# A change to a kernel

A Trainium2 kernel in Tile. Each change is traced through the code before it is run; then its result is given, and at the end why.

## The inputs

From the reference program:

~~~python
kernel_name = 'mk_xattn_ffn_d4_seqx_r8_e91ff7'
~~~

The reference program's inputs, by name, type and shape:

~~~text
x: float32 [128, 64, 128]
ctx_1024: float32 [128, 64, 128]
mask_Bx1xSxS2_if1: int32 [128, 1, 64, 64]
mask_Bx1x1xS2_bk0: bool [128, 1, 1, 64]
mask_Bx1xSxS2_ik1: int32 [128, 1, 64, 64]
mask_BxSxS2_ik1: int32 [128, 64, 64]
L0_xattn_W_q: float32 [128, 128]
L0_xattn_b_q: float32 [128]
L0_xattn_W_k: float32 [128, 128]
L0_xattn_b_k: float32 [128]
L0_xattn_W_v: float32 [128, 128]
L0_xattn_b_v: float32 [128]
L0_xattn_W_o: float32 [128, 128]
L0_xattn_b_o: float32 [128]
L0_ffn_gate_w: float32 [128, 8]
L0_ffn_gate_b: float32 [8]
L0_ffn_expert_w: float32 [8, 128, 128]
L0_ffn_expert_b: float32 [8, 128]
L1_xattn_Wq: float32 [128, 128]
L1_xattn_Wk: float32 [128, 128]
L1_xattn_Wv: float32 [128, 128]
L1_xattn_Wo: float32 [128, 128]
L1_xattn_rel_bias: float32 [16, 32]
L1_ffn_gate_w: float32 [2, 128]
L1_ffn_w1: float32 [2, 128, 512]
L1_ffn_b1: float32 [2, 512]
L1_ffn_w2: float32 [2, 512, 128]
L1_ffn_b2: float32 [2, 128]
L1_ffn_sw1: float32 [128, 512]
L1_ffn_sb1: float32 [512]
L1_ffn_sw2: float32 [512, 128]
L1_ffn_sb2: float32 [128]
L2_xattn_Wq: float32 [128, 128]
L2_xattn_bq: float32 [128]
L2_xattn_Wk: float32 [128, 128]
L2_xattn_bk: float32 [128]
L2_xattn_Wv: float32 [128, 128]
L2_xattn_bv: float32 [128]
L2_xattn_Wo: float32 [128, 128]
L2_xattn_bo: float32 [128]
L2_ffn_router_w: float32 [7, 128]
L2_ffn_routing_bias: float32 [7]
L2_ffn_sw1: float32 [352, 128]
L2_ffn_sw2: float32 [128, 352]
L2_ffn_sw3: float32 [352, 128]
L2_ffn_ew1: float32 [7, 352, 128]
L2_ffn_ew2: float32 [7, 128, 352]
L2_ffn_ew3: float32 [7, 352, 128]
L3_xattn_gamma: float32 [128]
L3_xattn_beta: float32 [128]
L3_ffn_Wq: float32 [4, 128, 128]
L3_ffn_bq: float32 [4, 128]
L3_ffn_Wk: float32 [4, 128, 128]
L3_ffn_bk: float32 [4, 128]
L3_ffn_Wv: float32 [4, 128, 128]
L3_ffn_bv: float32 [4, 128]
L3_ffn_Wg1: float32 [128, 128]
L3_ffn_bg1: float32 [128]
L3_ffn_Wg2: float32 [128, 4]
L3_ffn_bg2: float32 [4]
L3_ffn_Wo: float32 [128, 128]
L3_ffn_bo: float32 [128]
~~~

## The kernel

This version passes the check below. Parts that the changes do not touch are left out, as marked.

~~~python
import math
from contextlib import ExitStack
import numpy as np
import concourse.bass as bass
import concourse.tile as tile
from concourse import mybir
from concourse.masks import make_identity
from concourse._compat import with_exitstack
F32 = mybir.dt.float32
I32 = mybir.dt.int32
U8 = mybir.dt.uint8
BF16 = mybir.dt.bfloat16
AF = mybir.ActivationFunctionType
ALU = mybir.AluOpType
AX = mybir.AxisListType
PSUM = bass.MemoryType.PSUM
P = 128
S = 64
D = 128
H = 16
DK = 8
NB = 128
NPAIR = NB // 2
TP = 4
NG = NPAIR // TP
GB = 2 * TP
GT = GB * S
VC = 96
EPS = 1e-5
NEG = -float(2**100)
# ... lines 31 to 33 left out
R_LEN = 1171
C_BQ0, C_BK0, C_BV0, C_BQ2, C_BK2, C_BG1, C_B1, C_LEN = 0, 1, 2, 3, 4, 5, 6, 18
M_L0, M_L1, M_L2, M_E0, M_L3, M_LEN = 0, 4, 8, 12, 20, 34
FW = 3072
# ... lines 38 to 50 stand in the diff
        self.slot = None
        self.uses = 0
        self.end = 0.0
        self.full, self.parts, self.readers = [], [], []
class Op:
    def __init__(self, durs, fn, pri, lat, mode, port):
        self.durs, self.fn, self.pri, self.lat, self.mode, self.port = durs, fn, pri, lat, mode, port
        self.eng = next(iter(durs)) if len(durs) == 1 else None
        self.deps, self.succ, self.res = set(), [], []
    def emit(self):
        return self.fn() if len(self.durs) == 1 else self.fn(self.eng)
class Plan:
# ... lines 63 to 74 stand in the diff
            deps.update(x.full)
            deps.update(x.parts)
        for x in w:
            deps.update(x.full)
            deps.update(x.parts)
            deps.update(x.readers)
        for x in p:
            deps.update(x.full)
            deps.update(x.readers)
        for x in r:
            x.readers.append(o)
        for x in w:
            x.full, x.parts, x.readers = [o], [], []
        for x in p:
            x.parts.append(o)
        deps.discard(o)
        for x in {id(x): x for x in (*r, *w, *p, *hold)}.values():
            if x.tag is not None:
                x.uses += 1
                o.res.append(x)
        self.ops.append(o)
        return o
    def order(self):
        ready = [[] for _ in range(5)]
        free = [0.0] * 5
        mode = None
# ... lines 101 to 111 left out
        while len(done) < len(self.ops):
            best = None
            for e in range(5):
                cands, lo = [], None
                for o in ready[e]:
# ... lines 117 to 136 left out
                            break
                        t = max(t, f[n - 1])
                    if t is None:
                        continue
# ... lines 141 to 147 stand in the diff
            assert best is not None, "no op can start"
            _, t, e, o = best
            for n in o.durs:
                ready[n].remove(o)
# ... lines 152 to 157 left out
            o.eng = e
            free[e] = t + o.durs[e]
            if e == PE:
                mode = o.mode
# ... lines 162 to 177 left out
def kernel_body(ctx: ExitStack, tc: tile.TileContext, a: dict, out: bass.AP):
    nc = tc.nc
    V, A, G, T, SY = nc.vector, nc.scalar, nc.gpsimd, nc.tensor, nc.sync
    const = ctx.enter_context(tc.tile_pool(name="const", bufs=1))
    psum = ctx.enter_context(tc.tile_pool(name="psum", bufs=1, space=PSUM))
    def bc(ap, axis, shape):
        return ap.unsqueeze(axis).to_broadcast(shape)
    def sb(name, shape, dt=F32):
        return const.tile(shape, dt, name=name)
    ident = sb("ident", [P, P])
    ones = sb("ones", [P, P])
    cst = sb("cst", [P, 8])
    cols = sb("cols", [P, C_LEN])
    rows = sb("rows", [P, R_LEN])
    mats = sb("mats", [P, M_L3, P])
    expb = sb("expb", [8, D])
# ... lines 194 to 233 stand in the diff
    vaugs = [sb(f"vaug{i}", [P, 2 * GB * VC + 8]) for i in range(2)]
    counts = {t: n for t, (n, _) in spec.items()}
    kinds["h"] = [hbig[:, i, :] for i in range(NH)]
    kinds["h3"], kinds["hx"] = kinds["h"][:6], kinds["h"][6:]
    kinds["h2"] = [hbig[:, i, :] for i in range(NH // 2, NH)]
    hflat = hbig.rearrange("p n c -> p (n c)")
    kinds["wt"] = [hflat[:, i * EW : (i + 1) * EW] for i in range(3)]
# ... lines 241 to 243 left out
    kinds["b"] = [psum.tile([P, GT], F32, name=f"b{i}") for i in range(4)]
    kinds["S"] = [psum.tile([P, 4, GT], F32, name="S")]
    kinds["kv"] = [None, None]
    kinds["turn"] = [None]
    for t in ("h", "h2", "h3", "hx", "wt", "gg", "mw", "b", "S", "kv", "turn"):
        counts[t] = len(kinds[t])
    plan = Plan(counts, 2)
    op = plan.op
    def tl(r):
        return kinds[r.tag][r.slot]
    def g4(ap):
        return ap.rearrange("p (t d) -> p t d", t=TP)
    def tok_major(ap, g, i):
        return ap[g * GB : (g + 1) * GB].rearrange("(t i) q k -> i q t k", i=2)[i]
    X = [Res() for _ in range(NG)]
# ... lines 259 to 266 stand in the diff
            SY.dma_start(out=d, in_=s_)
        return op(SP, 0.68 * n, fn, r=r, w=w, p=p, pri=pri, lat=lat, **kw)
    def mats_in(lo, hi):
        return a["mats"][lo:hi].rearrange("n p d -> p n d")
    def setup():
        make_identity(nc, ident)
# ... lines 273 to 278 stand in the diff
            G.memset(oaug[64:128, n + 8 : n + 16], 1.0)
    C = W["cst"]
    op(POOL, 2.0, setup, p=[C], pri=-9)
    for i in range(2):
        op(POOL, 2.0, lambda i=i: G.memset(kbds[i], 0.0), w=[KB[i]], pri=-8)
        op(DVE, 1.0, lambda i=i: V.memset(vaugs[i], 0.0), w=[VA[i]], pri=-8)
    dma(cst, a["cst"], p=[C], pri=-9)
    dma(cols, a["cols"], p=[C], pri=-9)
    dma(mats[:, M_L0:M_L1], mats_in(M_L0, M_L1), w=[W["m0"]], pri=-9, lat=4)
# ... lines 288 to 291 left out
    op(DVE, 0.3, scale_bq, r=[C], p=[W["bq"]], pri=-9)
# ... lines 293 to 298 left out
    dma(rows, a["rows"].partition_broadcast(P), w=[W["rows"]], pri=-1, lat=4)
    dma(mats[:, M_E0:M_L3], mats_in(M_E0, M_L3), w=[W["e0"]], pri=1, lat=5)
    dma(expb, a["expert_b"], p=[W["e0"]], pri=1)
    dma(gws, a["gws"], p=[W["misc"]], pri=1)
    dma(mats[:, M_L1:M_L2], mats_in(M_L1, M_L2), w=[W["m1"]], pri=9, lat=4)
    dma(fw[:, 0:1536], a["l1_w1"], p=[W["fw"]], pri=16, lat=6)
    dma(
        fw[:, 1536:3072].rearrange("p (c d) -> p c d", d=D),
        a["l1_w2"].rearrange("(c p) d -> p c d", p=P), p=[W["fw"]], pri=16, lat=6,
    )
# ... lines 309 to 317 stand in the diff
    op(DVE, 0.6, b2_row, w=[W["rows"]], pri=-4)
    pbv = Res("b")
    op(
        PE, 0.25,
        lambda: T.matmul(
            tl(pbv)[:, 0:D], lhsT=cols[:, C_BV0 : C_BV0 + 1].to_broadcast([P, P]), rhs=mats[:, M_L0 + 3, :],
            start=True, stop=True,
        ),
        r=[C, W["m0"]], w=[pbv], pri=-5, mode="f",
# ... lines 327 to 344 left out
        op(PE, 4.0, rel_mm, r=[relr, rbr], w=[pb], pri=40, mode="s")
# ... lines 346 to 353 left out
    def stats(g, pri, src=None, dst=None, R=None, M=None):
# ... lines 355 to 357 left out
        def fn():
            s_ = tl(st).rearrange("p (t k) -> p t k", t=TP)
            for t in range(TP):
                V.bn_stats(s_[:, t, :], y()[:, t, :])
            for t in range(TP):
                V.bn_aggr(m[:, g, t, :], s_[:, t, :])
        op(DVE, 1.15, fn, r=[X[g] if R is None else R, st], w=[MV[g] if M is None else M], pri=pri)
    def pow_rs(g, pri, m, dst, M, R):
        def fn():
            G.tensor_scalar(ve[:, g, :], m[:, g, :, 1], EPS, None, ALU.add)
            G.tensor_tensor(dst[:, g, :], ve[:, g, :], mhalf.to_broadcast([P, TP]), ALU.pow)
            if dst is rstd:
                G.tensor_scalar(ve[:, g, :], m[:, g, :, 0], -1.0, None, ALU.mult)
                G.tensor_tensor(nmr[:, g, :], ve[:, g, :], rstd[:, g, :], ALU.mult)
        op(POOL, 1.8 if dst is rstd else 1.3, fn, r=[M, C], w=[R], pri=pri)
    def ln_stats(g, pri):
        pow_rs(g, pri, mv, rstd, MV[g], RS[g])
    def ln_xn(g, pri, after=(), hold=(), tag="xn"):
        xn = Res(tag)
        def fn(e):
            y = g4(tl(xn))
            for t in range(TP):
                n = slice(t, t + 1)
                if e == ACT:
                    A.activation(
                        y[:, t, :], xg[g][:, t, :], AF.Identity, bias=nmr[:, g, n], scale=rstd[:, g, n]
                    )
                else:
                    V.tensor_scalar(
                        y[:, t, :], xg[g][:, t, :], mv[:, g, t, 0:1], rstd[:, g, n], ALU.subtract, ALU.mult
                    )
        op(
            ACT, 1.6, fn, r=[X[g], RS[g], MV[g]], w=[xn], hold=hold, pri=pri, after=after, alt=[(DVE, 1.3)], port=True
        )
        return xn
    def transpose4(src, dst, pri):
        b = Res("b")
        def fn():
            y = g4(tl(src))
            for t in range(TP):
                T.transpose(tl(b)[:, t * P : (t + 1) * P], y[:, t, :], ident)
        op(PE, 0.46, fn, r=[src, C], w=[b], hold=[dst], pri=pri, mode="f")
        return b
    def copy_out(b, dst, pri, scale=None):
        def fn(e):
            if e == DVE:
                V.tensor_scalar(tl(dst), tl(b), 1.0 if scale is None else scale, None, ALU.mult)
            elif scale is None:
                A.copy(tl(dst), tl(b))
            else:
                A.activation(tl(dst), tl(b), AF.Copy, scale=scale)
        op(ACT, 0.6, fn, r=[b], w=[dst], pri=pri, alt=[(DVE, 0.7)])
    def layer_norm(g, pri, tag, scale=None, after=(), hold=()):
        ln_stats(g, pri)
        xn = ln_xn(g, pri, after, hold)
        xnT = Res(tag)
# ... lines 414 to 428 left out
    def proj(w, wr, src, dst, pri, bias_=None, scale=1.0, extra=()):
# ... lines 430 to 434 left out
        def fn(e):
            if e == DVE:
                V.tensor_scalar(tl(dst), tl(b), scale, 0.0 if bias_ is None else bias_, ALU.mult, ALU.add)
            elif bias_ is None:
                A.activation(tl(dst), tl(b), AF.Copy, scale=scale)
            else:
                A.activation(tl(dst), tl(b), AF.Identity, bias=bias_, scale=scale)
        op(ACT, 0.69, fn, r=[b, W["bq"]], w=[dst], pri=pri, alt=[(DVE, 0.75)])
    def fill_kbd(k, kv, kb, pri):
        def fn():
            kbd = kbds[kv.slot]
            for t in range(4):
                SY.dma_start(
                    out=kbd.rearrange("(n t) e c -> t n e c", t=4)[t][:, t, :],
                    in_=tl(k).rearrange("(n t) c -> t n c", t=4)[t],
                )
        op(SP, 2.7, fn, r=[k, *KB], w=[kb], hold=[kv], pri=pri, lat=2.2)
# ... lines 452 to 454 left out
    def vproj(srcs, ws, wr, kv, va, pri, extra=()):
        b = Res("b")
        n = len(srcs)
        def fn():
            for bb in range(GB):
                for e in range(n):
                    for par in range(2):
                        T.matmul(
                            tl(b)[64 * par : 64 * par + 64, bb * 64 : bb * 64 + 64],
                            lhsT=tl(srcs[e])[:, bb * 64 : bb * 64 + 64],
                            rhs=ws[e][:, par * 64 : par * 64 + 64],
                            start=(e == 0),
                            stop=(e == n - 1),
                        )
# ... lines 469 to 476 left out
    def vproj_by_batch(src, w, wr, kv, va, pri, bias_off, extra=()):
        b = Res("b")
        def fn():
            for n in range(TP):
                for i in range(2):
                    bb = 2 * n + i
                    T.matmul(
                        tl(b)[64 * i : 64 * i + 64, n * P : (n + 1) * P],
                        lhsT=tl(src)[:, bb * 64 : bb * 64 + 64], rhs=w, start=True, stop=True,
                    )
        op(PE, 0.9, fn, r=[src, wr, *extra], w=[b], hold=[kv], pri=pri, mode="c")
# ... lines 488 to 500 left out
        op(DVE, 1.5, evac, r=[b, W["rows"], *VA], w=[va], hold=[kv], pri=pri)
    def scores(q, kv, kb, v, pri, keymask=None):
        sc = Res("S")
        def fn():
            ps, qT, kbd = tl(sc), tl(q), kbds[kv.slot]
            if keymask is not None:
                km = tl(keymask).bitcast(BF16).rearrange("p (b k) -> p b k", k=S)
                for i in range(2):
                    for r in range(4):
                        row = slice(32 * r, 32 * r + 1)
                        T.matmul(
                            ps[64 * i : 64 * i + 64, r, :],
                            lhsT=ones_bf[row, :],
                            rhs=bc(km[row, 4 * v + i : 4 * v + i + 3 : 2, :], 2, [1, 2, 4, S]),
                            start=True,
                            stop=False,
                        )
            for u in range(2):
                for i in range(2):
                    b = 4 * v + 2 * u + i
                    for r in range(4):
                        row = slice(32 * r, 32 * r + 32)
                        T.matmul(
                            ps[64 * i : 64 * i + 64, r, u * 256 : u * 256 + 256],
                            lhsT=qT[row, 64 * b : 64 * b + 64],
                            rhs=kbd[row, :, 64 * b : 64 * b + 64],
                            start=keymask is None,
                            stop=keymask is None or u == 1,
                        )
        extra = [] if keymask is None else [keymask, C]
        op(PE, 0.92 if keymask is None else 1.17, fn, r=[q, kb, *extra], w=[sc], hold=[kv], pri=pri, mode="s")
# ... lines 532 to 536 left out
    def maximum(s, pri, src=None):
        mxr = Res("mx")
        R = s if src is None else src
        def fn():
            y = tl(R) if src is None else tl(R).rearrange("p r c -> p (r c)")
            V.tensor_reduce(tl(mxr), heads(y), AX.X, ALU.max)
        op(DVE, 2.22, fn, r=[R], w=[mxr], pri=pri)
# ... lines 544 to 548 left out
        def fn():
            for c in range(4):
                h = slice(c * n, c * n + n)
                y = heads(tl(s))[:, h, :]
                G.tensor_tensor(y, y, bc(tl(mxr)[:, h], 2, [P, n, S]), ALU.subtract)
        op(POOL, 3.9, fn, r=[mxr], w=[s], pri=pri)
    def attend(s, kv, va, v, pri):
        po = Res("b", acc=True)
        for u in range(2):
            ps = []
            for p in range(2):
                b, pT = Res("b"), Res("p")
                def tr(u=u, p=p, b=b):
# ... lines 562 to 592 left out
        def fn():
            V.reciprocal(tl(ri), tl(po)[:, 256:512])
            V.tensor_tensor(tl(oT)[:, 256 * v : 256 * v + 256], tl(po)[:, 0:256], tl(ri), ALU.mult)
        op(DVE, 2.15, fn, r=[po, ri], p=[oT], pri=pri)
    def product(s, kv, va, v, oT, pri):
        po = (Res("b"), Res("b"))
        def fn():
            for u in range(2):
                for t in range(4):
                    for r in range(4):
                        for i in range(2):
                            w0 = ((2 * v + u) * 4 + r) * VC + 8 * ((0, 5, 8, 1)[t] + i)
                            c = ((2 * r + u) * 4 + t) * S
                            row = slice(64 * i, 64 * i + 64)
                            T.matmul(
                                tl(po[i])[32 * r : 32 * r + 32, u * S : (u + 1) * S],
                                lhsT=vaugs[kv.slot][row, w0 : w0 + 32],
                                rhs=tl(s)[row, c : c + S],
                                start=(t == 0),
                                stop=(t == 3),
                            )
        op(PE, 1.3, fn, r=[s, va], w=po, hold=[kv, oT], pri=pri, mode="w")
# ... lines 615 to 621 left out
    def out_proj(g, oT, wo, wr, pri, last=False):
        py = Res("b")
        def fn():
            for t in range(TP):
                T.matmul(
                    tl(py)[:, t * P : (t + 1) * P], lhsT=tl(oT)[:, t * P : (t + 1) * P], rhs=wo, start=True, stop=True
                )
        op(PE, 0.89, fn, r=[oT, wr], w=[py], pri=pri, mode="f")
# ... lines 630 to 640 left out
    mark = {}
    def attention(g, layer, pri):
        gate = mark.get((g, layer), mark.get("ahead", ()))
        c = load_ctxT(g, pri, gate)
        kv = Res("kv")
        kb, va = Res(), Res()
        W_ = W[f"m{layer}"]
        m0 = (M_L0, M_L1, M_L2)[layer]
# ... lines 649 to 657 left out
        _, xnT = layer_norm(g, pri, "xnT", after=(*c.full, *m.full, *m.parts), hold=[kv])
# ... lines 659 to 679 left out
        bq = None if layer == 1 else bqs[:, n : n + 1]
# ... lines 681 to 690 left out
        for v in range(2):
# ... lines 692 to 705 left out
            elif layer == 1:
                op(
                    DVE, 2.3,
                    lambda sc=sc, s=s: V.tensor_tensor(
# ... lines 710 to 736 left out
    def l0f(g, pri):
        _, xnT = layer_norm(g, pri, "fx")
        mark[(g, 1)] = (plan.ops[-1],)
        pg, gt = Res("b"), Res("gt")
        def gate():
# ... lines 742 to 746 left out
        op(PE, 0.9, gate, r=[xnT, W["misc"]], w=[pg], hold=[gt], pri=pri, mode="f")
        full = [P, TP, 8]
        def parts():
# ... lines 750 to 772 left out
        op(DVE, 0.6, g1, r=[W["rows"]], w=[gt, pg], pri=pri)
        op(ACT, 0.23, lambda: A.activation(raw(), raw(), AF.Exp), w=[pg], pri=pri)
        op(DVE, 1.65, g2, w=[gt, pg], pri=pri)
        pw, wT = Res("b"), Res("fm")
        def tr():
# ... lines 778 to 780 left out
        op(PE, 0.46, tr, r=[gt, C], w=[pw], hold=[wT], pri=pri, mode="f")
# ... lines 782 to 789 left out
        op(PE, 1.0, eb, r=[wT, W["e0"]], w=[pb], pri=pri, mode="f")
# ... lines 791 to 811 left out
    def l1f(g, pri):
        xn, xnT = layer_norm(g, pri, "fx")
        mark[(g, 2)] = (plan.ops[-1],)
        add_row(g, R_B20, pri)
        pg, gt = Res("b"), Res("gt")
        def gate():
# ... lines 818 to 822 left out
        op(PE, 0.9, gate, r=[xnT, W["misc"]], w=[pg], hold=[gt], pri=pri, mode="f")
# ... lines 824 to 829 left out
        op(DVE, 0.35, choose, r=[pg], w=[gt], pri=pri)
# ... lines 831 to 846 left out
        for idx, n in enumerate((8, 9, 10, 11, 4, 5, 6, 7, 0, 1, 2, 3)):
            src = (m0T, m1T, xnT)[n // 4]
# ... lines 849 to 864 left out
        py = Res("b", acc=True)
        for t in range(TP):
            def down(t=t):
                for n in range(12):
                    T.matmul(
                        tl(py)[:, t * P : (t + 1) * P], lhsT=tl(hs[n])[:, t * P : (t + 1) * P], rhs=w2f[:, n, :],
                        start=(n == 0), stop=(n == 11),
                    )
            op(PE, 2.76, down, r=[*hs.values(), W["fw"]], p=[py], pri=pri, mode="f")
        mark.setdefault("l1f", []).append(plan.ops[-1])
# ... lines 875 to 880 stand in the diff
            for t in range(TP):
                T.matmul(
# ... lines 883 to 989 stand in the diff
        for c in range(3):
            n = min(P, HID - c * P)
            pa, pc, sl, h = Res("b"), Res("b"), Res("fm"), Res("h2")
            hs.append(h)
            for ps, off in ((pa, 0), (pc, HID)):
                op(
                    PE, 0.855 * nt / 4,
                    lambda ps=ps, off=off, c=c, n=n: T.matmul(
                        tl(ps)[0:n, 0:m], lhsT=w()[:, off + c * P : off + c * P + n], rhs=tl(xT)[:, 0:m],
# ... lines 999 to 1014 left out
        py = Res("b", acc=True)
        for t in range(nt):
            def down(t=t):
                w2 = w()[:, 2 * HID : EW].rearrange("p (c d) -> p c d", d=D)
                for c in range(3):
                    n = min(P, HID - c * P)
                    T.matmul(
                        tl(py)[:, t * P : (t + 1) * P], lhsT=tl(hs[c])[0:n, t * P : (t + 1) * P],
                        rhs=w2[0:n, c, :], start=(c == 0), stop=(c == 2),
                    )
# ... lines 1025 to 1034 stand in the diff
                V.scalar_tensor_tensor(
# ... lines 1036 to 1065 stand in the diff
        yg = Res("k")
        for t in range(TP):
            n = TP * g + t
            op(
# ... lines 1070 to 1086 stand in the diff
        cv = Res("fx")
        for i in range(2):
            for n in range(2):
                b0 = g * GB + 4 * n + 2 * i
                dma(
# ... lines 1092 to 1095 left out
                    p=[cv], pri=pri, lat=3.0, after=mark["gate3"],
                )
        c = load_ctxT(g, pri, mark["gate3"])
        _, xnT = layer_norm(g, pri, "xnT", scale=1.0 / math.sqrt(D))
# ... lines 1100 to 1110 left out
        op(PE, 0.6, sc, r=[xnT, c], w=[b], hold=[s], pri=pri, mode="c")
        full = [P, TP, S]
# ... lines 1113 to 1127 left out
        def sums():
            V.tensor_reduce(tl(sm)[:, 0:TP], g4(tl(s)), AX.X, ALU.add)
            V.reciprocal(tl(sm)[:, 0:TP], tl(sm)[:, 0:TP])
        op(DVE, 0.6, sums, r=[s], w=[sm], pri=pri)
        pt, pT = Res("b"), Res("p")
        def tr():
            for n in range(2):
                T.transpose(tl(pt)[:, n * P : (n + 1) * P], tl(s)[:, n * P : (n + 1) * P], ident)
        op(PE, 0.23, tr, r=[s, C], w=[pt], hold=[pT], pri=pri, mode="f")
        op(ACT, 0.37, lambda: A.copy(tl(pT)[:, 0:256], tl(pt)[:, 0:256]), r=[pt], w=[pT], pri=pri)
        pos_, y = (Res("b"), Res("b")), Res("o")
# ... lines 1139 to 1150 left out
        op(PE, 1.0, av, r=[pT, cv], w=pos_, hold=[y], pri=pri, mode="v")
# ... lines 1152 to 1161 left out
        stats(g, pri, src=lambda: g4(tl(y)), dst=mv3, R=y, M=M3)
# ... lines 1163 to 1169 left out
        op(DVE, 1.3, norm, r=[R3, M3], w=[y], pri=pri)
# ... lines 1171 to 1180 left out
    def mix(gs, pri):
        nb = GB * len(gs)
        after = (*mark["gate3"], *mark.get("mixed", ()))
        xnTs, pooled = [], Res("gg")
        for n, g in enumerate(gs):
            _, xnT = layer_norm(g, pri, "h3", after=after)
# ... lines 1187 to 1232 left out
        op(DVE, 2.3, choose, r=[pg, W["rows"], C], w=[sel], pri=pri)
        op(ACT, 0.2, lambda: A.activation(cells()[1][3], cells()[1][3], AF.Exp), w=[sel], pri=pri)
        def weigh():
# ... lines 1236 to 1241 left out
            dg = tl(pooled)[0:nb, 64 : 64 + 4 * nb].rearrange("p (e b) -> p e b", e=4)
            for e in range(4):
                V.tensor_scalar(dg[:, e, :], ident[0:nb, 0:nb], wm[:, e : e + 1], None, ALU.mult)
        op(DVE, 1.5, weigh, r=[C], w=[sel, pooled], pri=pri)
# ... lines 1246 to 1257 left out
        op(PE, 0.4, b3mm, r=[pooled, W["misc2"]], w=[pb], pri=pri, mode="f")
# ... lines 1259 to 1265 left out
        mixw = Res("mw")
# ... lines 1267 to 1270 left out
        op(DVE, 0.7, put, r=[pb, pd], w=[mixw], pri=pri)
        mark["mixed"] = mixw.full
        return xnTs, mixw, nb
    def l3f(g, n, xnT, mixw, nb, pri):
        def b3T(i):
            return tl(mixw)[:, i * nb + GB * n : i * nb + GB * n + GB]
# ... lines 1277 to 1279 left out
        kv = Res("kv")
        kb, va = Res(), Res()
        for e in range(4):
            xe = Res("hx")
            op(
                POOL, 1.1,
                lambda e=e, xe=xe: G.tensor_tensor(
# ... lines 1287 to 1293 stand in the diff
        for i, (dst, w0) in enumerate(((q, q0), (k, k0))):
            b = Res("b", acc=True)
            for e in range(4):
                op(
                    PE, 0.86,
                    lambda e=e, w0=w0, b=b: T.matmul(
                        tl(b), lhsT=l3m[:, w0 + e, :], rhs=tl(xs[e]), start=(e == 0), stop=(e == 3)
                    ),
                    r=[xs[e], W["l3"]], p=[b], hold=[dst], pri=pri, mode="f",
# ... lines 1303 to 1314 left out
        for v in range(2):
            sc = scores(q, kv, kb, v, pri)
            s = Res("s")
            if v == 0:
                mxr = maximum(s, pri, src=sc)
                op(
                    DVE, 2.4,
                    lambda sc=sc, s=s, mxr=mxr: V.tensor_tensor(
# ... lines 1323 to 1335 left out
            po = attend(s, kv, va, v, pri)
            normalise(po, oT, v, pri)
        def b_v(e):
            y = tl(oT).rearrange("p (b q) -> p b q", q=S)
            (G if e == POOL else V).tensor_tensor(y, y, bc(b3T(2), 2, v3_), ALU.add)
        op(POOL, 1.2, b_v, r=[mixw], w=[oT], pri=pri, alt=[(DVE, 0.7)], port=True)
# ... lines 1342 to 1354 stand in the diff
                attention(g, part, pri)
    dma(
        fw[:, 0 : 14 * P].rearrange("p (n d) -> p n d", d=P), mats_in(M_L3, M_LEN), w=[W["fw"], W["l3"]],
# ... lines 1358 to 1379 stand in the diff
            o.emit()
def _relative_one_hot():
    hot = np.zeros((32, 127), np.float32)
    bounds = [8, 12, 16, 23, 32, 46]
# ... lines 1384 to 1389 left out
def _constants():
    return np.tile(np.arange(8, 0, -1, dtype=np.float32), (P, 1))
# ... lines 1392 to 1397 left out
def _layouts(i):
# ... lines 1399 to 1418 left out
    d["cols"] = np.stack(
# ... lines 1420 to 1422 left out
        axis=1,
# ... lines 1424 to 1429 left out
    d["gws"] = np.concatenate(
        [i["L0_ffn_gate_w"], i["L1_ffn_gate_w"].T, i["L2_ffn_router_w"].T, i["L3_ffn_Wg2"]], axis=1
    )
    d["b3"] = np.stack([_by_dim(i["L3_ffn_bq"]), _by_dim(i["L3_ffn_bk"]), i["L3_ffn_bv"]])
    d["expert_b"] = i["L0_ffn_expert_b"]
    d["l1_w1"] = np.concatenate([*i["L1_ffn_w1"], i["L1_ffn_sw1"]], axis=1)
    d["l1_w2"] = np.concatenate([*i["L1_ffn_w2"], i["L1_ffn_sw2"]], axis=0)
    w2 = np.zeros((E2 + 1, 3 * P, D), np.float32)
    w2[:, :HID] = np.stack([*i["L2_ffn_ew2"], i["L2_ffn_sw2"]]).transpose(0, 2, 1)
    w1 = np.stack([*i["L2_ffn_ew1"], i["L2_ffn_sw1"]]).transpose(0, 2, 1)
    w3 = np.stack([*i["L2_ffn_ew3"], i["L2_ffn_sw3"]]).transpose(0, 2, 1)
    w2 = w2.reshape(E2 + 1, 3, P, D).transpose(0, 2, 1, 3).reshape(E2 + 1, P, 3 * D)
# ... lines 1442 to 1448 stand in the diff
    import concourse.bacc as _bacc
    from concourse.bass_utils import run_bass_kernel_spmd as _run
    arrays = _layouts({k: np.asarray(v) for k, v in inputs.items()})
    nc = _bacc.Bacc("TRN2", target_bir_lowering=False, num_devices=1)
# ... lines 1453 to 1458 left out
    out = nc.dram_tensor("out_0", (NB, S, D), F32, kind="ExternalOutput").ap()
# ... lines 1460 to 1463 left out
~~~

## The check

Each version is built for the chip and then run in the instruction-level simulator with its race detector on. The run must end, and the outputs must be finite and agree with the reference within bounds. A version can fail by a data race, a semaphore race, a deadlock, NaN or inf, wrong values, a read of memory that it has not written, or a refusal by the build. The simulator fills memory that was never written with NaN and refuses most reads of bytes that still belong to an earlier tile. Tile gives a tile its slot at its first write; tiles of one tag take their slots in the order in which the code first writes them, while other ready work may be reordered; a deadlock over slots is found when the kernel is built.

## Change 1, to the kernel above

~~~diff
--- before.py
+++ after.py
@@ -38,13 +38,23 @@
 NH = 14
 E2, HID = 7, 352
 EW = 2 * HID + 3 * D
-BN = 3
+BN = 2
 BT = BN * P
 NBLK = (NB * S + E2 * (BT - 1)) // BT
 NTHR = -(-NB * S // BT)
+CAP = NB * S + BT
+FILL = 11
+S_THR, S_J, S_BASE, S_E = 0, NTHR, NTHR + NBLK, NTHR + NBLK + E2
+S_LEN = S_E + E2
+ROUTE = "p"
+ROUND = (0, 4, 8, 12, 14, 15)
+SPREAD = 8.0
+EARLY, PRI_SH, PRI_LATE = 9, 1500, 4001
 GATE = 4
-SKEW, SKEW3, ALT = 15.0, 12.0, 0.5
+SKEW, SKEW3, ALT, WINDOW = 15.0, 12.0, 0.5, 0.2
 PE, ACT, DVE, POOL, SP = range(5)
+PRI = {
+}
 class Res:
     def __init__(self, tag=None, acc=False):
         self.tag, self.acc = tag, acc
@@ -63,12 +73,17 @@
     LAT = {PE: 0.30, ACT: 0.20, DVE: 0.15, POOL: 0.20, SP: 2.3}
     def __init__(self, slots, acc_max):
         self.ops = []
+        self.stage = ""
         self.slots = slots
         self.acc_max = acc_max
     def op(
         self, eng, dur, fn, r=(), w=(), p=(), hold=(), pri=0, lat=None, mode=None, after=(), alt=(), port=False
     ):
+        path = fn.__qualname__.split("locals>.")
+        name = f"{self.stage} {path[1].strip('.<>')} {path[-1]} {eng}"
+        pri += PRI.get(name, 0.0)
         o = Op({eng: dur, **dict(alt)}, fn, (pri, len(self.ops)), lat, mode, port)
+        o.name = name
         deps = o.deps
         deps.update(after)
         for x in r:
@@ -141,7 +156,7 @@
                     cands.append((t, o))
                     lo = t if lo is None else min(lo, t)
                 if cands:
-                    pick = min((o.pri, t, o) for t, o in cands if t <= lo + 0.2)
+                    pick = min((o.pri, t, o) for t, o in cands if t <= lo + WINDOW)
                     key = pick[1] + (pick[2].durs[e] if len(pick[2].durs) > 1 else 0.0) * ALT
                     if best is None or key < best[0]:
                         best = (key, pick[1], e, pick[2])
@@ -194,40 +209,40 @@
     gws = sb("gws", [P, 21])
     b3 = sb("b3", [4, 3, D])
     tri = sb("tri", [P, P])
-    srt = sb("srt", [P, NTHR + NBLK + 1])
+    srt = sb("srt", [P, S_LEN])
     ones_bf = sb("ones_bf", [P, S], BF16)
     mhalf = sb("mhalf", [P, 1])
     bqs = sb("bqs", [P, 2])
     scrap = sb("scrap", [P, 1])
     bias = sb("bias", [P, H * S])
     oaug = sb("oaug", [P, 48])
-    lg = sb("lg", [P, NPAIR, E2])
+    run = sb("run", [P, E2])
     mv = sb("mv", [P, NG, TP, 2])
     rstd = sb("rstd", [P, NG, TP])
     nmr = sb("nmr", [P, NG, TP])
     ve = sb("ve", [P, NG, TP])
     mv3 = sb("mv3", [P, NG, TP, 2])
     rs3 = sb("rs3", [P, NG, TP])
-    tok = sb("tok", [P, 4, NPAIR])
-    pos = sb("pos", [P, NPAIR], I32)
-    wrow = sb("wrow", [P, NBLK], I32)
-    small = sb("small", [P, 3 * NBLK])
+    tok = sb("tok", [P, 3, NPAIR])
+    ypos = sb("ypos", [P, NPAIR], I32)
+    tab = sb("tab", [1, 2 * NBLK], I32)
     xg = [sb(f"x{g}", [P, TP, D]) for g in range(NG)]
     fw = sb("fw", [P, FW])
     hbig = sb("hbig", [P, NH, GT])
-    xs_d = tc.dram_tile([NBLK * BT, D], F32, name="xs_d")
+    xs_d = tc.dram_tile([E2 * CAP, D], F32, name="xs_d")
     ys_d = tc.dram_tile([NBLK * BT, D], F32, name="ys_d")
     desc = cst
-    mx, tw, wsh, posf = (tok[:, n, :] for n in range(4))
+    mxs, wsh, posf = (tok[:, n, :] for n in range(3))
     gate0, gate1, router, wg2 = gws[:, 0:8], gws[:, 8:10], gws[:, 10:17], gws[:, 17:21]
     fw2 = fw[:, 14 * P : 14 * P + EW]
     l3m = fw[:, 0 : 14 * P].rearrange("p (n d) -> p n d", d=P)
     w2f = fw[:, 1536:3072].rearrange("p (c d) -> p c d", d=D)
     spec = {
-        "c": (3, [P, GT]), "q": (3, [P, GT]), "k": (2, [P, GT]), "o": (2, [P, GT]),
+        "c": (2, [P, GT]), "q": (3, [P, GT]), "k": (2, [P, GT]), "o": (2, [P, GT]),
         "xnT": (1, [P, GT]), "xn": (2, [P, GT]), "fx": (3, [P, GT]), "fm": (3, [P, GT]), "p": (4, [P, GT]),
         "s": (3, [P, 2048]), "m": (2, [P, 256]), "mb": (3, [P, 256]), "mx": (3, [P, 32]), "ri": (2, [P, 256]),
         "st": (4, [P, TP * 6]), "gt": (2, [P, 72]),
+        "rt": (2, [P, 400]),
     }
     kinds = {t: [sb(f"{t}{i}", shape) for i in range(n)] for t, (n, shape) in spec.items()}
     kbds = [sb(f"kbd{i}", [P, 4, GT]) for i in range(2)]
@@ -259,8 +274,9 @@
     MV = [Res() for _ in range(NG)]
     RS = [Res() for _ in range(NG)]
     KB, VA = [Res(), Res()], [Res(), Res()]
-    W = {n: Res() for n in ("cst", "m0", "m1", "m2", "e0", "rows", "fw", "fw2", "misc", "misc2", "bq", "l3", "bias", "lg")}
-    XS, YS, SORT = Res(), Res(), Res()
+    W = {n: Res() for n in ("cst", "m0", "m1", "m2", "e0", "rows", "fw", "fw2", "misc", "misc2", "bq", "l3", "bias")}
+    XS, YS, RUN, POS, YPOS, TAB = (Res() for _ in range(6))
+    WSH = [Res() for _ in range(NG)]
     def dma(dst, src, r=(), w=(), p=(), pri=0, n=1, lat=None, **kw):
         def fn():
             d, s_ = (dst() if callable(dst) else dst), (src() if callable(src) else src)
@@ -273,6 +289,7 @@
         G.memset(ones, 1.0)
         G.memset(ones_bf, 1.0)
         G.memset(mhalf, -0.5)
+        G.memset(run, 0.0)
         G.memset(oaug, 0.0)
         for n in (0, 32):
             G.memset(oaug[0:64, n : n + 8], 1.0)
@@ -309,9 +326,11 @@
     dma(mats[:, M_L2:M_E0], mats_in(M_L2, M_E0), w=[W["m2"]], pri=30, lat=4)
     for dst, src in ((b3, a["b3"].rearrange("n e d -> e n d")), (tri, a["tri"]), (srt, a["srt"])):
         dma(dst, src, p=[W["misc2"]], pri=40)
-    x_rows = a["x"].rearrange("b q d -> (b q) d")
-    dma(xs_d[0 : NB * S], x_rows, w=[XS], pri=60, lat=20)
-    dma(xs_d[NB * S :], x_rows[0 : NBLK * BT - NB * S], w=[XS], pri=60, lat=20)
+    for n in range(E2 * CAP // (FILL * P)):
+        dma(
+            xs_d[n * FILL * P : (n + 1) * FILL * P].rearrange("(p k) d -> p k d", p=P),
+            bc(ones, 1, [P, FILL, D]), r=[C], p=[XS], pri=14 + n, lat=6,
+        )
     def b2_row():
         V.tensor_tensor(rows[:, R_B20 : R_B20 + D], rows[:, R_B20 : R_B20 + D], rows[:, R_B21 : R_B21 + D], ALU.add)
         V.tensor_tensor(rows[:, R_B20 : R_B20 + D], rows[:, R_B20 : R_B20 + D], rows[:, R_SB2 : R_SB2 + D], ALU.add)
@@ -875,6 +894,17 @@
         op(DVE, 0.69, lambda: V.tensor_tensor(xg[g], xg[g], g4(tl(py)), ALU.add), r=[py], w=[X[g]], pri=pri)
         stats(g, pri)
     def route(g, pri):
+        g0 = max(n for n in ROUND if n <= g)
+        m = min([n for n in (*ROUND, NG) if n > g]) - g0
+        if g == g0:
+            mark["rt"] = Res("rt")
+        rt = mark["rt"]
+        nt, n = m * TP, m * TP * E2
+        full = [P, nt, E2]
+        def part(i):
+            return tl(rt)[:, i * n : i * n + n].rearrange("p (t e) -> p t e", e=E2)
+        def col(i):
+            return tl(rt)[:, 3 * n + nt * i : 3 * n + nt * i + nt]
         _, xnT = layer_norm(g, pri, "fx")
         pr = Res("b")
         def fn():
@@ -883,107 +913,135 @@
                     tl(pr)[:, 8 * t : 8 * t + E2], lhsT=tl(xnT)[:, t * P : (t + 1) * P], rhs=router,
                     start=True, stop=True,
                 )
-        op(PE, 0.9, fn, r=[xnT, W["misc"]], w=[pr], pri=pri, mode="f")
+        op(PE, 0.9, fn, r=[xnT, W["misc"]], w=[pr], hold=[rt], pri=pri, mode="f")
+        k = (g - g0) * TP
         op(
             DVE, 0.2,
             lambda: V.tensor_tensor(
-                lg[:, TP * g : TP * g + TP, :],
+                part(0)[:, k : k + TP, :],
                 tl(pr)[:, 0 : 8 * TP].rearrange("p (t e) -> p t e", e=8)[:, :, 0:E2],
                 bc(rows[:, R_RB : R_RB + E2], 1, [P, TP, E2]), ALU.add,
             ),
-            r=[pr, W["rows"]], p=[W["lg"]], pri=pri,
-        )
-    def sort(pri):
-        full = [P, NPAIR, E2]
-        gate = mark["l1f"]
-        L = W["lg"]
-        oh, su0, su1, rank, misc = (Res("h2") for _ in range(5))
-        TOK = SORT
-        def v3(r, n=NPAIR):
-            return tl(r)[:, 0 : n * E2].rearrange("p (n e) -> p n e", e=E2)
-        mark["routed"] = list(L.parts)
-        op(DVE, 0.35, lambda: V.tensor_scalar(lg, lg, -50.0, 50.0, ALU.max, ALU.min), w=[L], pri=pri)
-        op(ACT, 1.9, lambda: A.activation(lg, lg, AF.Exp, scale=-1.0), w=[L], pri=pri)
-        def s1():
-            V.tensor_scalar(lg, lg, 1.0, None, ALU.add)
-            V.reciprocal(lg, lg)
-            V.tensor_reduce(mx, lg, AX.X, ALU.max)
-            V.tensor_tensor(v3(oh), lg, bc(mx, 2, full), ALU.is_equal)
-            V.tensor_tensor(v3(oh), v3(oh), bc(desc[:, 0:E2], 1, full), ALU.mult)
-            V.tensor_reduce(tw, v3(oh), AX.X, ALU.max)
-            V.tensor_tensor(v3(oh), v3(oh), bc(tw, 2, full), ALU.is_equal)
-        op(DVE, 6.5, s1, r=[L, C], w=[oh, TOK], pri=pri, after=gate)
-        pre, tot = Res("b"), Res("b")
-        for ps, m in ((tot, ones), (pre, tri)):
-            op(
-                PE, 0.86,
-                lambda ps=ps, m=m: T.matmul(
-                    tl(ps)[:, 0 : NPAIR * E2], lhsT=m, rhs=tl(oh)[:, 0 : NPAIR * E2], start=True, stop=True
-                ),
-                r=[oh, W["misc2"], C], w=[ps], pri=pri, mode="f",
-            )
-        def s2():
-            s_ = [tl(r)[:, 0 : (NPAIR + 1) * E2].rearrange("p (n e) -> p n e", e=E2) for r in (su0, su1)]
-            V.memset(s_[0][:, 0:1, :], 0.0)
-            V.memset(s_[1][:, 0:1, :], 0.0)
-            V.tensor_copy(s_[0][:, 1:, :], tl(tot)[:, 0 : NPAIR * E2].rearrange("p (n e) -> p n e", e=E2))
-            step, src = 1, 0
-            while step < NPAIR:
-                f, to = s_[src], s_[1 - src]
-                V.tensor_copy(to[:, 1 : 1 + step, :], f[:, 1 : 1 + step, :])
-                V.tensor_tensor(to[:, 1 + step :, :], f[:, 1 + step :, :], f[:, 1 : NPAIR + 1 - step, :], ALU.add)
-                step, src = 2 * step, 1 - src
-            sums = s_[src]
-            cnt = sums[:, NPAIR, :]
-            cmp = tl(misc)[:, 0 : E2 * NTHR].rearrange("p (e n) -> p e n", e=E2)
-            nb, ends = small[:, 0:E2], small[:, 16 : 16 + E2]
-            V.tensor_tensor(cmp, bc(cnt, 2, [P, E2, NTHR]), bc(srt[:, 0:NTHR], 1, [P, E2, NTHR]), ALU.is_gt)
-            V.tensor_reduce(nb, cmp, AX.X, ALU.add)
-            V.tensor_copy(ends[:, 0:1], nb[:, 0:1])
-            for e in range(1, E2):
-                V.tensor_tensor(ends[:, e : e + 1], ends[:, e - 1 : e], nb[:, e : e + 1], ALU.add)
-            V.tensor_tensor(nb, ends, nb, ALU.subtract)
-            V.tensor_scalar(nb, nb, float(BT), None, ALU.mult)
+            r=[pr, W["rows"]], p=[rt], pri=pri,
+        )
+        if g < g0 + m - 1:
+            return
+        op(DVE, 0.2, lambda: V.tensor_scalar(part(0), part(0), -50.0, 50.0, ALU.max, ALU.min), w=[rt], pri=pri)
+        op(
+            ACT, 0.2 + 0.1 * m, lambda: A.activation(tl(rt)[:, 0:n], tl(rt)[:, 0:n], AF.Exp, scale=-1.0), w=[rt],
+            pri=pri,
+        )
+        def r2():
+            w, oh, mx, key = part(0), part(1), col(0), col(1)
+            V.tensor_scalar(w, w, 1.0, None, ALU.add)
+            V.reciprocal(w, w)
+            V.tensor_reduce(mx, w, AX.X, ALU.max)
+            V.tensor_tensor(oh, w, bc(mx, 2, full), ALU.is_equal)
+            V.tensor_tensor(oh, oh, bc(desc[:, 0:E2], 1, full), ALU.mult)
+            V.tensor_reduce(key, oh, AX.X, ALU.max)
+            V.tensor_tensor(oh, oh, bc(key, 2, full), ALU.is_equal)
+        op(DVE, 1.1 + 0.3 * m, r2, r=[C], w=[rt], pri=pri)
+        def r3():
+            oh, sums = part(1), part(2)
+            G.tensor_scalar(sums[:, 0, :], run, 1.0, None, ALU.mult)
+            for t in range(nt):
+                G.tensor_tensor(sums[:, t + 1, :] if t < nt - 1 else run, sums[:, t, :], oh[:, t, :], ALU.add)
+        op(POOL, 0.3 + 0.8 * m, r3, w=[rt, RUN], pri=pri - 1)
+        rank = Res("b")
+        def count():
+            for w, i, k in ((tri, 1, True), (ones, 2, False)):
+                T.matmul(tl(rank)[:, 0:n], lhsT=w, rhs=tl(rt)[:, i * n : i * n + n], start=k, stop=not k)
+        op(PE, 0.3 + 0.1 * m, count, r=[rt, W["misc2"], C], w=[rank], pri=pri - 1, mode="f")
+        cs = slice(TP * g0, TP * g0 + nt)
+        def r4():
+            w, oh = part(0), part(1)
             V.tensor_tensor(
-                v3(rank), tl(pre)[:, 0 : NPAIR * E2].rearrange("p (n e) -> p n e", e=E2), sums[:, 0:NPAIR, :], ALU.add
-            )
-            V.tensor_tensor(v3(rank), v3(rank), bc(nb, 1, full), ALU.add)
-            V.tensor_tensor(v3(rank), v3(rank), v3(oh), ALU.mult)
-            V.tensor_reduce(posf, v3(rank), AX.X, ALU.add)
-            V.tensor_copy(pos, posf)
-        POS, WR = mark["POS"], mark["WR"]
-        op(DVE, 11.0, s2, r=[oh, tot, pre, W["misc2"]], w=[su0, su1, rank, misc, TOK, POS], pri=pri, after=gate)
-        def s3():
-            own = tl(misc)[:, 0 : NBLK * E2].rearrange("p (n e) -> p n e", e=E2)
-            ends, of = small[:, 16 : 16 + E2], small[:, 32 : 32 + NBLK]
-            V.tensor_tensor(
-                own, bc(ends, 1, [P, NBLK, E2]), bc(srt[:, NTHR : NTHR + NBLK], 2, [P, NBLK, E2]), ALU.is_le
-            )
-            V.tensor_reduce(of, own, AX.X, ALU.add)
-            V.tensor_scalar(of, of, float(E2 - 1), float(P), ALU.min, ALU.mult)
-            V.tensor_scalar(wrow, of, srt[:, NTHR + NBLK : NTHR + NBLK + 1], None, ALU.add)
-        op(DVE, 1.2, s3, r=[W["misc2"]], w=[misc, TOK, WR], pri=pri)
-        def s4_():
+                w, tl(rank)[:, 0:n].rearrange("p (t e) -> p t e", e=E2),
+                bc(srt[:, S_BASE : S_BASE + E2], 1, full), ALU.add,
+            )
+            V.tensor_tensor(w, w, oh, ALU.mult)
+            V.tensor_reduce(posf[:, cs], w, AX.X, ALU.add)
+            V.tensor_copy(col(3).bitcast(I32), posf[:, cs])
+        op(DVE, 0.5 + 0.3 * m, r4, r=[rank, W["misc2"]], w=[rt], p=[POS], pri=pri - 1)
+        def r5():
+            mx, tw = col(0), col(1)
             V.tensor_scalar(mx, mx, 1e-8, float(np.float32(1.0 - 1e-8)), ALU.max, ALU.min)
             V.tensor_scalar(tw, mx, 0.5, 1e-8, ALU.add, ALU.add)
             V.tensor_scalar(tw, tw, 0.5, 2.0, ALU.max, ALU.min)
             V.reciprocal(tw, tw)
-            V.tensor_scalar(wsh, tw, 0.5, None, ALU.mult)
-            V.tensor_tensor(mx, mx, tw, ALU.mult)
-        op(DVE, 1.4, s4_, w=[TOK, mark["WSH"]], pri=pri)
-    def scatter(g, pri):
-        xn = ln_xn(g, pri, mark["POS"].full, tag="p")
-        def fn(t):
-            n = TP * g + t
+            V.tensor_scalar(wsh[:, cs], tw, 0.5, None, ALU.mult)
+            V.tensor_tensor(mxs[:, cs], mx, tw, ALU.mult)
+        op(DVE, 0.8, r5, w=[rt, *WSH[g0 : g0 + m]], pri=pri)
+        def scatter(xn, k, t):
             w = G.indirect_dma_start(
-                out=xs_d, out_offset=bass.IndirectOffsetOnAxis(ap=pos[:, n : n + 1], axis=0),
+                out=xs_d, out_offset=bass.IndirectOffsetOnAxis(ap=col(3).bitcast(I32)[:, k + t : k + t + 1], axis=0),
                 in_=g4(tl(xn))[:, t, :], in_offset=None,
             )
             tc.declare_no_dep(w.ins, group="scatter", reason="rows of other tokens")
             tc.add_to_no_dep_group("scatter", w.ins)
             G.memset(scrap, 0.0)
-        for t in range(TP):
-            op(POOL, 1.3, lambda t=t: fn(t), r=[xn, mark["POS"]], p=[XS], pri=pri, lat=2.3)
+        fill = [o for o in XS.parts if o not in mark["scatter"]]
+        pos_ = list(POS.parts)
+        for k in range(m):
+            q = pri + (SPREAD * k if m > 2 else -8)
+            xn = ln_xn(g0 + k, q, after=pos_, tag=ROUTE)
+            for t in range(TP):
+                o = op(
+                    POOL, 1.3, lambda t=t, k=k, xn=xn: scatter(xn, TP * k, t), r=[xn, rt], p=[XS], pri=q, lat=2.3,
+                    after=fill,
+                )
+                mark["scatter"].add(o)
+    def table(pri):
+        tot, t0, t1 = Res("b"), Res("p"), Res("p")
+        op(
+            PE, 0.25, lambda: T.matmul(tl(tot)[:, 0:E2], lhsT=ones, rhs=run, start=True, stop=True),
+            r=[RUN, C], w=[tot], hold=[t0, t1], pri=pri, mode="f",
+        )
+        def seven(i):
+            return tl(t1)[:, 400 + 8 * i : 400 + 8 * i + E2]
+        cnt, nb, ends, bb, base, dg = (lambda i=i: seven(i) for i in range(6))
+        ebase = srt[:, S_BASE : S_BASE + E2]
+        def b1():
+            V.tensor_copy(cnt(), tl(tot)[:, 0:E2])
+            y = tl(t0)[:, 0 : E2 * NTHR].rearrange("p (e n) -> p e n", e=E2)
+            full = [P, E2, NTHR]
+            V.tensor_tensor(y, bc(cnt(), 2, full), bc(srt[:, S_THR : S_THR + NTHR], 1, full), ALU.is_gt)
+            V.tensor_reduce(nb(), y, AX.X, ALU.add)
+            V.tensor_copy(ends()[:, 0:1], nb()[:, 0:1])
+            for e in range(1, E2):
+                V.tensor_tensor(ends()[:, e : e + 1], ends()[:, e - 1 : e], nb()[:, e : e + 1], ALU.add)
+            V.tensor_tensor(bb(), ends(), nb(), ALU.subtract)
+            V.scalar_tensor_tensor(base(), bb(), -float(BT), ebase, ALU.mult, ALU.add)
+            full = [P, NBLK, E2]
+            own, tmp = (
+                tl(r)[:, 0 : NBLK * E2].rearrange("p (j e) -> p j e", e=E2) for r in (t0, t1)
+            )
+            js = bc(srt[:, S_J : S_J + NBLK], 2, full)
+            V.tensor_tensor(own, bc(bb(), 1, full), js, ALU.is_le)
+            V.tensor_tensor(tmp, bc(ends(), 1, full), js, ALU.is_le)
+            V.tensor_tensor(own, own, tmp, ALU.subtract)
+            V.tensor_tensor(tmp, own, bc(srt[:, S_E : S_E + E2], 1, full), ALU.mult)
+            of = tl(t0)[:, 400 : 400 + NBLK]
+            V.tensor_reduce(of, tmp, AX.X, ALU.add)
+            V.tensor_copy(tab[:, NBLK : 2 * NBLK], of[0:1])
+            V.scalar_tensor_tensor(tmp, js, float(BT), bc(base(), 1, full), ALU.mult, ALU.add)
+            V.tensor_tensor(tmp, tmp, own, ALU.mult)
+            V.tensor_reduce(of, tmp, AX.X, ALU.add)
+            V.tensor_copy(tab[:, 0:NBLK], of[0:1])
+        op(DVE, 6.0, b1, r=[tot, W["misc2"]], w=[t0, t1, TAB], pri=pri)
+        def b2():
+            V.tensor_scalar(nb(), base(), -1.0, None, ALU.mult)
+            V.tensor_copy(dg()[:, 0:1], nb()[:, 0:1])
+            V.tensor_tensor(dg()[:, 1:E2], nb()[:, 1:E2], nb()[:, 0 : E2 - 1], ALU.subtract)
+            full = [P, NPAIR, E2]
+            y = tl(t0)[:, 0 : NPAIR * E2].rearrange("p (n e) -> p n e", e=E2)
+            z = tl(t1)[:, 0:NPAIR]
+            V.tensor_tensor(y, bc(posf, 2, full), bc(ebase, 1, full), ALU.is_ge)
+            V.tensor_tensor(y, y, bc(dg(), 1, full), ALU.mult)
+            V.tensor_reduce(z, y, AX.X, ALU.add)
+            V.tensor_tensor(z, z, posf, ALU.add)
+            V.tensor_copy(ypos, z)
+        op(DVE, 3.0, b2, r=[POS, W["misc2"]], w=[t0, t1, YPOS], pri=pri + 500)
     def swiglu(xT, nt, w, wr, pri, after=()):
         m = nt * P
         hs = []
@@ -1025,10 +1083,10 @@
             op(PE, 0.69, down, r=[*hs, wr], p=[py], pri=pri, mode="f")
         return py
     def shared(g, pri):
-        xn = ln_xn(g, pri, mark["routed"])
-        xnT = Res("fx")
+        xn = ln_xn(g, pri, mark["l1f"])
+        xnT = Res("p")
         copy_out(transpose4(xn, xnT, pri), xnT, pri)
-        py = swiglu(xnT, TP, lambda: fw2, W["fw2"], pri, after=mark["l1f"] + mark["routed"])
+        py = swiglu(xnT, TP, lambda: fw2, W["fw2"], pri, after=mark["l1f"])
         def fn():
             for t in range(TP):
                 n = TP * g + t
@@ -1036,30 +1094,40 @@
                     xg[g][:, t, :], tl(py)[:, t * P : (t + 1) * P], wsh[:, n : n + 1], xg[g][:, t, :],
                     ALU.mult, ALU.add,
                 )
-        mark.setdefault("sh", []).append(op(DVE, 1.4, fn, r=[py, mark["WSH"]], w=[X[g]], pri=pri))
+        mark.setdefault("sh", []).append(op(DVE, 1.4, fn, r=[py, WSH[g]], w=[X[g]], pri=pri))
     def block(j, pri):
         wt, xb, xbT = Res("wt"), Res("q"), Res("fx")
-        op(
-            POOL, 1.0,
-            lambda: G.indirect_dma_start(
-                out=tl(wt), out_offset=None, in_=a["l2_w"],
-                in_offset=bass.IndirectOffsetOnAxis(ap=wrow[:, j : j + 1], axis=0),
-            ),
-            r=[mark["WR"]], w=[wt], pri=pri - 1, lat=5, after=mark["l1f"],
+        def load(dst, src, col, top):
+            at = nc.values_load(
+                tab[0:1, col : col + 1], engines=[mybir.EngineType.SP], min_val=0, max_val=top,
+                skip_runtime_bounds_check_because="made from counts of tokens",
+            )
+            SY.dma_start(out=dst(), in_=src(at))
+        op(
+            SP, 1.5,
+            lambda: load(lambda: tl(wt), lambda at: a["l2_w"][bass.ds(at, P), :], NBLK + j, (E2 - 1) * P),
+            r=[TAB], w=[wt], pri=pri - 1, lat=5, after=mark["l1f"],
         )
         rows_j = slice(j * BT, (j + 1) * BT)
         def view(r):
             return tl(r)[:, 0:BT].rearrange("p (t d) -> p t d", d=D)
-        dma(lambda: view(xb), xs_d[rows_j].rearrange("(t p) d -> p t d", p=P), r=[XS], w=[xb], pri=pri - 1)
+        op(
+            SP, 1.5,
+            lambda: load(
+                lambda: view(xb), lambda at: xs_d[bass.ds(at, BT), :].rearrange("(t p) d -> p t d", p=P),
+                j, E2 * CAP - BT,
+            ),
+            r=[TAB, XS], w=[xb], hold=[wt], pri=pri - 1, lat=3,
+        )
         b = Res("b")
         def tr():
             for t in range(BN):
                 T.transpose(tl(b)[:, t * P : (t + 1) * P], view(xb)[:, t, :], ident)
-        op(PE, 0.33, tr, r=[xb, C], w=[b], hold=[xbT], pri=pri, mode="f")
-        op(ACT, 0.47, lambda: A.copy(tl(xbT)[:, 0:BT], tl(b)[:, 0:BT]), r=[b], w=[xbT], pri=pri)
+        op(PE, 0.115 * BN, tr, r=[xb, C], w=[b], hold=[xbT], pri=pri, mode="f")
+        op(ACT, 0.14 + 0.11 * BN, lambda: A.copy(tl(xbT)[:, 0:BT], tl(b)[:, 0:BT]), r=[b], w=[xbT], pri=pri)
         py = swiglu(xbT, BN, lambda: tl(wt), wt, pri)
         yb = Res("o")
-        o = op(ACT, 0.47, lambda: A.copy(tl(yb)[:, 0:BT], tl(py)[:, 0:BT]), r=[py], w=[yb], pri=pri)
+        o = op(ACT, 0.14 + 0.11 * BN, lambda: A.copy(tl(yb)[:, 0:BT], tl(py)[:, 0:BT]), r=[py], w=[yb], pri=pri)
         mark.setdefault("blk", []).append(o)
         dma(ys_d[rows_j].rearrange("(t p) d -> p t d", p=P), lambda: view(yb), r=[yb], p=[YS], pri=pri)
     def gather(g, pri):
@@ -1070,17 +1138,17 @@
                 POOL, 1.0,
                 lambda t=t, n=n: G.indirect_dma_start(
                     out=g4(tl(yg))[:, t, :], out_offset=None, in_=ys_d,
-                    in_offset=bass.IndirectOffsetOnAxis(ap=pos[:, n : n + 1], axis=0),
+                    in_offset=bass.IndirectOffsetOnAxis(ap=ypos[:, n : n + 1], axis=0),
                 ),
-                r=[YS, mark["POS"]], p=[yg], pri=pri, lat=2.6,
+                r=[YS, YPOS], p=[yg], pri=pri, lat=2.6,
             )
         def fn():
             for t in range(TP):
                 n = TP * g + t
                 V.scalar_tensor_tensor(
-                    xg[g][:, t, :], g4(tl(yg))[:, t, :], mx[:, n : n + 1], xg[g][:, t, :], ALU.mult, ALU.add
-                )
-        op(DVE, 1.4, fn, r=[yg, mark["WSH"]], w=[X[g]], pri=pri)
+                    xg[g][:, t, :], g4(tl(yg))[:, t, :], mxs[:, n : n + 1], xg[g][:, t, :], ALU.mult, ALU.add
+                )
+        op(DVE, 1.4, fn, r=[yg, WSH[g]], w=[X[g]], pri=pri)
         stats(g, pri)
     def l3x(g, pri):
         m = load_mask("m_bss", g, pri, mark["gate3"])
@@ -1287,7 +1355,7 @@
                     tl(xe).rearrange("p (b q) -> p b q", q=S), tl(xnT).rearrange("p (b q) -> p b q", q=S),
                     bc(wbc(e), 2, v3_), ALU.mult,
                 ),
-                r=[xnT, mixw], w=[xe], hold=[kv], pri=pri,
+                r=[xnT, mixw], w=[xe], hold=[kv], pri=pri, after=mark["hx"],
             )
             xs.append(xe)
         q, k = Res("q"), Res("k")
@@ -1342,13 +1410,13 @@
         out_proj(g, oT, l3m[:, 1, :], W["l3"], pri, last=True)
         for i in range(2):
             dma(tok_major(out, g, i), xg[g][64 * i : 64 * i + 64], r=[X[g]], pri=pri)
-    for n in ("POS", "WR", "WSH"):
-        mark[n] = Res()
+    mark["scatter"] = set()
     for g in range(NG):
         base = 10.0 * g
         stats(g, base - 0.5)
         for layer, part in enumerate((0, l0f, 1, l1f, 2, route)):
             pri = base + SKEW * layer
+            plan.stage = part.__name__ if callable(part) else f"x{part}"
             if callable(part):
                 part(g, pri)
             else:
@@ -1358,22 +1426,32 @@
         pri=500, lat=8, after=mark["l1f"],
     )
     dma(fw2, a["l2_w"][E2 * P : (E2 + 1) * P], w=[W["fw2"]], pri=499, lat=6, after=mark["l1f"])
-    sort(1000)
+    plan.stage = "table"
+    table(1000)
+    for g in range(EARLY):
+        plan.stage = "shared"
+        shared(g, PRI_SH + g)
+    for j in range(NBLK):
+        plan.stage = "block"
+        block(j, 2000 + 2 * j)
+    mark["l1f"].append(mark["blk"][-3])
+    for g in range(EARLY, NG):
+        plan.stage = "shared"
+        shared(g, PRI_LATE + 10 * g)
+    mark["gate3"] = tuple(mark["blk"])
+    mark["hx"] = tuple(mark["sh"])
     for g in range(NG):
-        scatter(g, 1001)
-    for g in range(NG):
-        shared(g, 3000 + g)
-    for j in range(NBLK):
-        block(j, 2000 + 2 * j)
-    mark["gate3"] = tuple(mark["sh"]) + tuple(mark["blk"])
-    for g in range(NG):
+        plan.stage = "gather"
         gather(g, 4000 + 10 * g)
     for c in range(0, NG, GATE):
         gs = range(c, c + GATE)
         for g in gs:
+            plan.stage = "l3x"
             l3x(g, 4000 + 10 * g)
+        plan.stage = "mix"
         xnTs, mixw, nb = mix(gs, 4000 + 10 * c)
         for n, g in enumerate(gs):
+            plan.stage = "l3f"
             l3f(g, n, xnTs[n], mixw, nb, 4000 + 10 * g + SKEW3)
     with tc.manual_schedule():
         for o in plan.order():
@@ -1442,7 +1520,8 @@
     d["l2_w"] = np.concatenate([w1, w3, w2], axis=2).reshape((E2 + 1) * P, EW)
     d["tri"] = np.triu(np.ones((P, P), np.float32), 1)
     d["srt"] = np.concatenate(
-        [np.tile(np.arange(NTHR) * BT, (P, 1)), np.tile(np.arange(NBLK), (P, 1)), np.arange(P)[:, None]], axis=1
+        [np.tile(v, (P, 1)) for v in (np.arange(NTHR) * BT, np.arange(NBLK), np.arange(E2) * CAP, np.arange(E2) * P)],
+        axis=1,
     ).astype(np.float32)
     return {k: np.ascontiguousarray(v) for k, v in d.items()}
 def kernel(**inputs):
~~~

### Trace

1. The hunks in order.
- Constants: `BN` 3→2, so `BT` = 256, `NBLK` = (8192+1785)//256 = 38, `NTHR` = 32; new `CAP` = 8448, `ROUND`, `S_*` offsets, `PRI`.
- `Plan.op`: builds a name from `fn.__qualname__` and adds `PRI.get(name, 0.0)`. `order`: 0.2 becomes `WINDOW`.
- Buffers: `lg`, `pos`, `wrow`, `small` go; `run`, `ypos`, `tab` come; `tok` has 3 rows; `srt` widens to 84; tag "c" 3→2; new tag "rt", 2 × [128,400]; `xs_d` has 7·8448 rows.
- Resources: `W["lg"]` and `SORT` go; `RUN, POS, YPOS, TAB, WSH[g]` come.
- Setup: `G.memset(run, 0.0)`; `xs_d` is filled from `ones` instead of from `x`.
- `route`: collects logits of m groups in one "rt" tile, then ranks and scatters; `sort` and `scatter` are replaced by this and `table`.
- `shared`, `block`, `gather`, `l3f`: new resources, register-addressed loads on SP, `ypos`, `mxs`, an added `after`.
- Driver: a new order of `table`, `shared`, `block`; `_layouts`: new `srt`.

2. Naming. Every printed `fn` is a function or lambda nested in `tile_decoder_kernel`, so its qualname contains `<locals>.` and `path[1]` exists. `PRI` is empty, so priorities stay as they were. This closes.

3. Space. Per partition: removed `lg` 1792, `small` 336, `wrow` 112, one `tok` row 256, one "c" slot 2048, together 4544 bytes. Added `rt` 3200, `tab` 304, `srt` 33·4 = 132, `run` 28, together 3664. The total falls by 880 before padding.

4. Fill of `xs_d`. 59136/(11·128) = 42 DMAs, exact. Trip 0 covers rows 0..1407, trip 20 rows 28160..29567, trip 41 rows 57728..59135. The source `bc(ones, 1, [P, FILL, D])` is [128,11,128], as is the destination, and `r=[C]` orders it behind `G.memset(ones, 1.0)`. Rows without a token hold 1.0, which is finite. Scatters wait through `after=fill`, which lists the `XS.parts` that are not scatters.

5. `route`, layout of "rt". NG = 16. Rounds start at 0, 4, 8, 12, 14, 15, with m = 4, 4, 4, 2, 1, 1. For m = 4: `nt` = 16, n = 112; `part(0)` is 0..111, `part(1)` 112..223, `part(2)` 224..335, and `col(3)` ends at 336+64 = 400, the tile's width. It fits.

6. `route`, writes of the logits. The lines are `k = (g - g0) * TP` and then `lambda: V.tensor_tensor(part(0)[:, k : k + TP, :], ...)`. The intended starts in round 0 are 0, 4, 8, 12. When does the lambda evaluate `k`? `Op` only stores `fn`; it runs in `o.emit()`, inside `for o in plan.order():`, after every call of `route` has returned. The lambda has no `k=k` default, so it reads the cell of the enclosing `route` call.
Is `k` assigned again in that call? For g = 0, 1, 2 the `if g < g0 + m - 1: return` leaves first, so k stays 0, 4, 8. For g = 3 the call continues to `for k in range(m):`, at the same function level, so it rebinds this very `k`. After the loop k = 3, not 12. (`for w, i, k in` inside `count` is local to `count` and does no harm; the scatter lambdas bind `k=k`.)

7. Consequences by number. In round 0, group 3 writes tokens 3..6, columns 21..48 of `part(0)`, on top of group 0's last tile and three of group 1's. Tokens 12..15, columns 84..111, get no logits. Round 1 (g = 7) also ends with k = 3, and so does round 2 (g = 11). Round 3 (m = 2, g = 13) ends with k = 1 instead of 4, so tokens 4..7 are missed. Rounds of m = 1 have k = 0 either way and are right.

8. Could something else have written columns 84..111 first? "rt" is a new tag whose slots are `const.tile` buffers, and no memset or DMA touches them in the printed code. Within round 0 the only writers before the clamp are the four logit writes. The next op is `V.tensor_scalar(part(0), part(0), -50.0, 50.0, ALU.max, ALU.min)`, which spans all 112 columns and thus reads 28 columns never written. The first round in a slot meets this on any schedule, since `w=[rt]` only orders the clamp after the four writers. The memory is NaN-filled there. The Trainium skill does not say what max and min give for NaN, so whether the NaN would survive the clamp is open; the unwritten read comes before that either way.

9. Rest of `route`. `r3`: `sums[:,0]` = `run`, then prefix sums, and the last add goes back to `run`, zeroed in setup. `count`: `tri` with start=True, `ones` with start=False, one group in one bank, as the Trainium skill's PSUM page asks of an accumulation group (the first matmul clears the bits, the rest add). Largest position is about 6·8448+8191 = 58879, exact in fp32. Only step 6 is wrong here.

10. `table`. `t0` uses 224, 266 and 448 columns, and 400..437 for `of` beside 0..265; `t1` uses 0..265 and 400..446 of 512. In `b2`, the sum of `dg` over experts up to e telescopes to −base[e], so `ypos` is the block-order row. It closes.

11. `block`. Offsets come from `tab`, written on partition 0 by `b1`, read under `r=[TAB]`; top row 59136−256 matches `E2 * CAP - BT`. Tiles of 256 columns fit "q" and "o". `mark["blk"][-3]` exists with 38 blocks. `WSH[g]` is written by `r5` for each round. The slot rules inside `order` are left out and are not judged.

12. Weighing. The late-bound `k` is met first and on every schedule: the clamp of the first round reads "rt" columns that no instruction wrote. If that read were tolerated, NaN would follow on the way, or, should the clamp swallow it, wrong routing for overwritten and missing groups. The forecast is a failure by reading memory never written, with NaN as the nearest alternative.

Verdict before the run: it reads memory that it has not written, or goes out of bounds (chance of passing: 4 in 100).

### Result

The version read memory that it had not written, or went out of bounds.

~~~text
RuntimeError: Attempt to read data for sbuf tensor rt0_151 (id: 92) accessed memory that's partially uninitialized
~~~

## Why change 1 failed

Another version passed the same check. Against the failing version:

~~~diff
--- before.py
+++ after.py
@@ -914,11 +914,11 @@
                     start=True, stop=True,
                 )
         op(PE, 0.9, fn, r=[xnT, W["misc"]], w=[pr], hold=[rt], pri=pri, mode="f")
-        k = (g - g0) * TP
+        at = (g - g0) * TP
         op(
             DVE, 0.2,
             lambda: V.tensor_tensor(
-                part(0)[:, k : k + TP, :],
+                part(0)[:, at : at + TP, :],
                 tl(pr)[:, 0 : 8 * TP].rearrange("p (t e) -> p t e", e=8)[:, :, 0:E2],
                 bc(rows[:, R_RB : R_RB + E2], 1, [P, TP, E2]), ALU.add,
             ),
~~~

`route` stores `k = (g - g0) * TP`, and the logit lambda indexes `part(0)[:, k : k + TP, :]` without a `k=k` default. The lambda runs only in `o.emit()`, after `route` has returned.

For the last group of a round the early `return` is not taken, so `for k in range(m):` rebinds the same variable. In the first round (m = 4) k ends at 3 instead of 12. That group writes tiles 3..6, and tiles 12..15, columns 84..111, are never written.

The clamp `V.tensor_scalar(part(0), part(0), -50.0, 50.0, ...)` reads all 112 columns. Likely this is the read of `rt0` that the message calls "partially uninitialized"; the message names the tensor but not the instruction. The deciding rule is Python's late binding of closures, read from the code, together with the checker's refusal of unwritten reads.

Renaming the variable to `at` in the assignment and the slice keeps it clear of the loop. That cures the fault: every group's logits land in their own columns.

A chip would be harmed too (not run): in each round of four groups one group's logits overwrite others, four tiles are routed from leftover bytes (three in the round of two groups), and the tokens get wrong experts and weights.

The trace in hindsight. The forecast was right, by the right cause. Step 6 decided it, by asking when the lambda reads `k` and finding the loop that rebinds it; step 8 carried it to the clamp. One false count, in step 7: "so tokens 4..7 are missed". In the round with m = 2, k = 1, so group 13 writes tiles 1..4; only 5..7 stay unwritten by that round. The counts of step 3 (880 bytes less), step 4 (42 fills), step 5 (400 columns) and step 9 (58879) hold on recount. The result settles that the unwritten read is refused. It leaves open what max and min make of NaN. The slot rules inside `order`, left out, were not judged.

To carry over. Where a builder stores lambdas and runs them after the enclosing function has returned, check each free variable for a later rebinding in that same function, such as a loop reusing its name, and evaluate the index with the last value.
